# A change to a kernel

A Trainium2 kernel in raw Bass. Each change is traced through the code before it is run; then its result is given, and at the end why.

## The inputs

From the reference program:

~~~python
kernel_name = 'mk_adaln_d1_jaxref_r4_6be65d'
~~~

The reference program's inputs, by name, type and shape:

~~~text
L0_attn_x: float32 [2, 2048, 256]
L0_attn_Wq: float32 [256, 256]
L0_attn_Wk: float32 [256, 256]
L0_attn_Wv: float32 [256, 256]
L0_attn_Wo: float32 [256, 256]
L0_ffn_w1s: float32 [256, 1024]
L0_ffn_w2s: float32 [256, 1024]
L0_ffn_w3s: float32 [1024, 256]
L0_ffn_W1: float32 [8, 256, 1024]
L0_ffn_W2: float32 [8, 256, 1024]
L0_ffn_W3: float32 [8, 1024, 256]
L0_ffn_Wg: float32 [256, 8]
L0_c: float32 [2, 256]
L0_wmod: float32 [256, 1536]
~~~

## The kernel

This version passes the check below. Parts that the changes do not touch are left out, as marked.

~~~python
import concourse.bass as bass
from concourse import mybir
from contextlib import ExitStack
F32 = mybir.dt.float32
F32R = mybir.dt.float32r
BF16 = mybir.dt.bfloat16
F16 = mybir.dt.float16
I32 = mybir.dt.int32
U32 = mybir.dt.uint32
ALU = mybir.AluOpType
ACT = mybir.ActivationFunctionType
AX = mybir.AxisListType
ds = bass.ds
P = 128
B, S, D = 2, 2048, 256
T = B * S
KD = D // P
H, HD = 16, 16
F = 1024
KF = F // P
E = 8
CHUNKS = T // P
TILE = 256
SUB = TILE // P
STEPS = T // TILE
TILES_MAX = T // TILE + E
SORTED = (TILES_MAX + 1) * TILE
XROW = D + 2
EPS = 1e-5
MASKED = -1e30
RING = 3
QK_LOADS = 8
VROW = 50
VCOLS = 3 * HD + 1
PAIRS = H // 2
QUADS = H // 4
LOOPED = ((3, 15), (19, 28))
class OwnOrder:
    def __init__(self, eng, sem, passed=0):
        self.eng, self.sem, self.passed, self.n = eng, sem, passed, 0
    def __call__(self, ins):
        ins.then_inc(self.sem, 1)
        self.n += 1
    def wait(self):
        self.eng.wait_ge(self.sem, self.passed + self.n)
    def step(self, ins):
        self(ins)
        self.wait()
class Tensors:
    def __init__(self, nc, stack):
        self.nc, self.stack = nc, stack
    def sb(self, name, shape, dtype=F32):
        return self.stack.enter_context(self.nc.sbuf_tensor(name, shape, dtype))
    def ps(self, name, shape):
        return self.stack.enter_context(self.nc.psum_tensor(name, shape, F32))
    def sem(self, name):
        return self.stack.enter_context(self.nc.semaphore(name))
def rsqrt(nc, order, y, variance, v, t, g):
    n = y.shape[-1]
    order.step(nc.gpsimd.tensor_tensor(v, variance, g.eps[:, 0:n], ALU.add))
    order(nc.gpsimd.tensor_tensor(y, v, g.minus_half[:, 0:n], ALU.pow))
    order.step(nc.gpsimd.tensor_tensor(v, v, g.minus_half[:, 0:n], ALU.mult))
    order.step(nc.gpsimd.tensor_tensor(t, y, y, ALU.mult))
    order.step(nc.gpsimd.tensor_tensor(t, t, v, ALU.mult))
    order.step(nc.gpsimd.tensor_tensor(t, t, g.three_halves[:, 0:n], ALU.add))
    return nc.gpsimd.tensor_tensor(y, y, t, ALU.mult)
def apart(nc, g, cell=0):
    nc.vector.tensor_copy(g.scrap[:, cell:cell + 1], g.scrap[:, 1:2])
def apart_on_pool(nc, g, cell):
    return nc.gpsimd.tensor_tensor(g.scrap[:, cell:cell + 1], g.scrap[:, 1:2], g.scrap[:, 1:2], ALU.add)
def setup(nc, g, dram):
    with ExitStack() as stack:
# ... lines 73 to 78 left out
        zeros = g.zeros
# ... lines 80 to 83 left out
        silu_done, dve_own, pool_own, zeroed = (
            t.sem(n) for n in ("silu_done", "s_dve_own", "s_pool_own", "zeroed"))
        pad_out = g.pad_out
        with nc.Block() as block:
            @block.sync
            def _(sp):
# ... lines 90 to 101 left out
                sp.dma_start(dram["qk"].rearrange("a f t -> (a f) t")[:, 0:P].rearrange("(m p) t -> p m t", p=P),
                             zeros[:, 0:1, 0:P].broadcast_to([P, 8, P])).then_inc(pad_out, 16)
                sp.dma_start(dram["v"][0:P, :].rearrange("p (a b) -> p a b", a=2),
                             zeros[:, 0:2, 0:H * VROW // 4].rearrange("p a b -> p a b").bitcast(BF16)
# ... lines 106 to 135 left out
            @block.scalar
            def _(act):
                act.wait_ge(cond_in, 16)
                nc.scalar.activation(cond_e[:], cond[:], ACT.Exp, scale=-1.0).then_inc(act_done, 1)
                act.wait_ge(wq_in, 48)
                nc.scalar.activation(g.wqkv_hi[:, :, 0:D], wqkv[:, :, 0:D], ACT.Copy,
                                     scale=HD ** -0.5).then_inc(act_done, 1)
                nc.scalar.activation(g.wqkv_hi[:, :, D:3 * D], wqkv[:, :, D:3 * D], ACT.Copy).then_inc(act_done, 1)
            @block.vector
# ... lines 145 to 165 left out
            def _(pe):
                pe.wait_ge(silu_done, 1)
                pe.wait_ge(wmod_in, 16)
                for n in range(2 * KD):
                    for k in range(KD):
                        last = nc.tensor.matmul(col_ps[:, n * B:(n + 1) * B], wmod[:, k, n * P:(n + 1) * P],
                                                cond_silu[:, k, :], start=(k == 0), stop=(k == KD - 1))
                last.then_inc(col_done, 1)
def load_tokens(sp, g, dram, m, u):
    sp.dma_start(g.x[:, ds(m * SUB, SUB), 0:D],
                 dram["x"][ds(m * TILE, TILE), :].rearrange("(s p) d -> p s d", p=P)).then_inc(g.x_in[u], 16)
def project(nc, g, dram):
    with ExitStack() as stack:
        t = Tensors(nc, stack)
        xn = t.sb("xn", [P, 2, SUB, D])
# ... lines 181 to 186 left out
        mean_var = t.sb("mean_var", [P, 2, SUB, 2])
        newv = t.sb("newv", [P, 2, SUB])
        rstd = t.sb("rstd", [P, 2, SUB])
# ... lines 190 to 198 left out
        def steps(eng, body):
            with eng.Fori(0, STEPS // 2 - 2) as k:
                for u in range(2):
                    body(2 * k + u, u, k, None)
            for k in range(STEPS // 2 - 2, STEPS // 2):
                for u in range(2):
                    body(2 * k + u, u, k, 2 * k + u)
        def inside(n, ahead):
            return n is None or n + ahead < STEPS
        with nc.Block() as block:
# ... lines 209 to 232 left out
            def _(pool):
# ... lines 234 to 241 left out
                def find_rstd(m, u, passed):
                    order = OwnOrder(pool, s["pool_own"], passed)
                    pool.wait_ge(s["var_ready"], m + 1)
                    rsqrt(nc, order, rstd[:, u], mean_var[:, u, :, 1], newv[:, u], newt[:, u],
                          g).then_inc(s["rstd_ready"], 1)
                    return order.n
                per = 0
                for m in range(3):
                    per = find_rstd(m, m % 2, m * per)
                def body(n, u, k, last):
                    if inside(last, 3):
                        find_rstd(n + 3, 1 - u, (n + 3) * per)
                    pool.wait_ge(s["v_1"], n + 1)
                    for c in range(SUB):
                        last_ins = nc.gpsimd.tensor_tensor(
                            v_rows[:, u, c, :, 2 * HD:3 * HD], v_rest[:, c].rearrange("p (h d) -> p h d", h=H),
                            v_rows[:, u, c, :, HD:2 * HD], ALU.subtract)
                    last_ins.then_inc(s["v_split"], 1)
                steps(pool, body)
            @block.scalar
            def _(act):
                def evacuate_h(m, u, batch):
                    act.wait_ge(s["h_transposed"], m + 1)
                    for kd in range(KD):
                        sc = g.scale_a[:].rearrange("p b m -> p (b m)")[:, ds(batch * KD + kd, 1)]
                        sh = g.shift_a[:].rearrange("p b m -> p (b m)")[:, ds(batch * KD + kd, 1)]
                        nc.scalar.activation(h_t[:, u, kd], h_ps[:, kd], ACT.Identity, bias=sh, scale=sc)
                        last_ins = nc.scalar.activation(h_hi[:, u, kd], h_ps[:, kd], ACT.Identity, bias=sh, scale=sc)
                    last_ins.then_inc(s["hi_ready"], 1)
                for b in range(B):
                    act.wait_ge(s["rows_done"], b + 1)
                    nc.scalar.activation(g.gate_a[:, b, :], qk_ps[:, b, 0, 0:D], ACT.Copy)
                    nc.scalar.activation(g.shift_b[:, b, :], qk_ps[:, b, 0, D:2 * D], ACT.Copy)
# ... lines 275 to 278 left out
                def body(n, u, k, last):
                    if inside(last, 1):
                        evacuate_h(n + 1, 1 - u, (n + 1) // (STEPS // B))
                    act.wait_ge(s["qk_done"], n + 1)
                    act.wait_ge(qk_out[u], 16 * (k + 1))
                    for half in range(2):
                        last_ins = nc.scalar.activation(
                            qk[:, u, 0, 2 * half:2 * half + 2].rearrange("p m t -> p (m t)"),
                            qk_ps[:, u, half], ACT.Copy)
                    last_ins.then_inc(s["qk_hi"], 1)
                    act.wait_ge(s["v_done"], n + 1)
                    act.wait_ge(v_out[u], 16 * (k + 1))
                    nc.scalar.activation(v_rows[:, u, :, :, 0:HD], v_ps[:, u].rearrange("p c (h d) -> p c h d", h=H),
                                         ACT.Copy).then_inc(s["v_0"], 1)
                steps(act, body)
            @block.vector
            def _(dve):
                def take_stats(m, u, k, passed):
                    order = OwnOrder(dve, s["dve_own"], passed)
                    dve.wait_ge(x_in[u], 16 * (k + 1))
                    apart(nc, g)
                    for c in range(SUB):
                        order(nc.vector.bn_stats(stats[:, u, c], g.x[:, ds(m * SUB + c, 1), 0:D].rearrange("p a d -> p (a d)")))
                    order.wait()
                    apart(nc, g, cell=2)
                    for c in range(SUB):
                        last_ins = nc.vector.bn_aggr(mean_var[:, u, c], stats[:, u, c])
                    last_ins.then_inc(s["var_ready"], 1)
                    return order.n
                def normalise(m, u):
                    dve.wait_ge(s["rstd_ready"], m + 1)
                    for c in range(SUB):
                        last_ins = nc.vector.tensor_scalar(
                            xn[:, u, c], g.x[:, ds(m * SUB + c, 1), 0:D].rearrange("p a d -> p (a d)"),
                            mean_var[:, u, c, 0:1], rstd[:, u, c:c + 1], ALU.subtract, ALU.mult)
                    last_ins.then_inc(s["xn_ready"], 1)
                def rest_of_h(m, u):
                    dve.wait_ge(s["hi_ready"], m + 1)
                    nc.vector.tensor_tensor(h_lo[:, u], h_t[:, u], h_hi[:, u].bitcast(F32),
                                            ALU.subtract).then_inc(s["lo_ready"], 1)
                per = take_stats(0, 0, 0, 0)
                take_stats(1, 1, 0, per)
# ... lines 321 to 324 left out
                def body(n, u, k, last):
                    if inside(last, 1):
                        rest_of_h(n + 1, 1 - u)
                    if inside(last, 2):
                        dve.wait_ge(s["h_transposed"], n + 1)
                        normalise(n + 2, u)
                    if inside(last, 3):
                        take_stats(n + 3, 1 - u, k + 1 + u, (n + 3) * per)
                    dve.wait_ge(s["qk_hi"], n + 1)
                    for half in range(2):
                        last_ins = nc.vector.tensor_tensor(
                            qk[:, u, 1, 2 * half:2 * half + 2].rearrange("p m t -> p (m t)"), qk_ps[:, u, half],
                            qk[:, u, 0, 2 * half:2 * half + 2].rearrange("p m t -> p (m t)").bitcast(F32), ALU.subtract)
                    last_ins.then_inc(s["qk_split"], 1)
                    dve.wait_ge(s["v_0"], n + 1)
                    dve.wait_ge(s["v_split"], n + 2)
                    nc.vector.tensor_tensor(
                        v_rest[:].rearrange("p c (h d) -> p c h d", h=H),
                        v_ps[:, u].rearrange("p c (h d) -> p c h d", h=H), v_rows[:, u, :, :, 0:HD],
                        ALU.subtract).then_inc(s["v_rest_ready"], 1)
                    dve.wait_ge(s["v_rest_ready"], n + 3)
                    nc.vector.tensor_copy(v_rows[:, u, :, :, HD:2 * HD],
# ... lines 347 to 349 left out
            def _(pe):
                def transpose_h(m, u):
                    pe.wait_ge(s["xn_ready"], m + 1)
                    for kd in range(KD):
                        for c in range(SUB):
                            last_ins = nc.tensor.transpose(h_ps[:, kd, c * P:(c + 1) * P],
                                                           xn[:, u, c, kd * P:(kd + 1) * P], g.ident[:])
                    last_ins.then_inc(s["h_transposed"], 1)
                pe.wait_ge(g.wmod_rest_in, 16)
# ... lines 359 to 368 left out
                def body(n, u, k, last):
# ... lines 370 to 373 left out
                    for m in range(4):
                        products(nc, qk_ps[:, u, m // 2, (m % 2) * TILE:(m % 2 + 1) * TILE],
                                 [(g.wqkv_hi[:, kd, m * P:(m + 1) * P], g.wqkv_lo[:, kd, m * P:(m + 1) * P],
                                   h_hi[:, u, kd], h_lo[:, u, kd]) for kd in range(KD)], s["qk_done"] if m == 3 else None)
                    pe.wait_ge(s["v_rest_ready"], n + 1)
                    for c in range(SUB):
# ... lines 380 to 386 left out
def products(nc, out, operands, done):
    n = len(operands)
    for i, (l_hi, l_lo, r_hi, r_lo) in enumerate(operands):
        nc.tensor.matmul(out, l_lo, r_hi, start=(i == 0), stop=False)
        nc.tensor.matmul(out, l_hi, r_lo, start=False, stop=False)
        last = nc.tensor.matmul(out, l_hi, r_hi, start=False, stop=(i == n - 1))
    if done is not None:
        last.then_inc(done, 1)
    return last
def load_queries_and_keys(sp, g, dram, c, r):
    for part in range(4):
        rows = slice(part, P, 4)
        q = dram["qk"][part // 2, 0:D, ds(c * P + P, P)].rearrange("(h x) t -> x h t", x=2 * HD)
        k = dram["qk"][part % 2, D:2 * D, ds(c * P, 2 * P)].rearrange("(h x) t -> x h t", x=2 * HD)
        sp.dma_start(g.q_stack[rows, r].bitcast(F32), q).then_inc(g.qk_in[r], 16)
        sp.dma_start(g.k_stack[rows, r].bitcast(F32), k).then_inc(g.qk_in[r], 16)
def load_values(sp, g, dram, c, r):
    sp.dma_start(g.v_win[:, r], dram["v"][ds(c * P, 2 * P), :].rearrange("(w p) n -> p w n", p=P)
                 ).then_inc(g.v_in[r], 16)
def attend(nc, g, dram):
    with ExitStack() as stack:
        t = Tensors(nc, stack)
        q_stack, k_stack, v_win, qk_in, v_in = g.q_stack, g.k_stack, g.v_win, g.qk_in, g.v_in
        neg_max = t.sb("neg_max", [P, RING, 4])
        probs = t.sb("probs", [P, 2, 4, P])
        pt = t.sb("pt", [P, RING, 2, 4, P], F16)
        pt_prev = t.sb("pt_prev", [P, RING, 2, 4, P], F16)
        v_minus = t.sb("v_minus", [P, RING, H * VROW], BF16)
        wo_gated = t.sb("wo_gated", [P, B, KD, D])
        inverse = t.sb("inverse_sums", [P, 2, PAIRS])
        att_raw = t.sb("att_raw", [P, 2, PAIRS, HD])
        att = t.sb("att", [P, 2, PAIRS, HD])
        att_t = t.sb("att_t", [P, KD, P])
        stats = t.sb("stats2", [P, 6])
        mean_var = t.sb("mean_var2", [P, 2])
        newv = t.sb("newv2", [P, 1])
        rstd = t.sb("rstd2", [P, 1])
        newt = t.sb("newt2", [P, 1])
        xn = t.sb("xn2", [P, D])
        h = t.sb("h2", [P, RING, D])
        h_t = t.sb("h2_t", [P, KD, P])
        s_ps = t.ps("s_ps", [P, 2, 2, 512])
        pt_ps = t.ps("pt_ps", [P, 2, 512])
        o_ps = t.ps("o_ps", [P, 512])
        rows_ps = t.ps("rows_ps", [P, 512])
        h_out = [t.sem(f"h_out{r}") for r in range(RING)]
        zero_out, gates_own, wo_ready = t.sem("zero_out"), t.sem("gates_own"), t.sem("wo_ready")
        names = ("scored", "joined_ready", "max_ready", "exp_done", "p_transposed", "hi_done", "lo_done", "prev_done",
                 "pv_done", "v_minus_ready", "o_used", "att_ready", "att_transposed", "att_t_ready", "projected",
                 "x_ready", "stats_ready", "var_ready", "rstd_ready", "xn_ready", "h_ready", "h_transposed",
                 "h_t_ready", "logits_done", "logits_used", "pool_own")
        s = {n: t.sem("a_" + n) for n in names}
        last_n = QUADS * CHUNKS
        def chunks(body, eng):
            c = 0
            for first, after in LOOPED + ((CHUNKS + 3, None),):
                while c < first:
                    body(c, c % RING, c // RING, c // (CHUNKS // B))
                    c += 1
                if after is not None:
                    with eng.Fori(0, (after - first) // RING) as k:
                        for v in range(RING):
                            body(first + v + RING * k, (first + v) % RING, k + (first + v) // RING, first // (CHUNKS // B))
                    c = after
        def within(c, back=0, ahead=0):
            return not isinstance(c, int) or back <= c < CHUNKS + back - ahead
        def live(n):
            return not isinstance(n, int) or 0 <= n < last_n
        def flat(a):
            return a.rearrange("p a d -> p (a d)")
        def quad(p):
            return s_ps[:, p % 2].rearrange("p b (h w t) -> p (b h) w t", h=2, w=2)
        with nc.Block() as block:
            @block.sync
            def _(sp):
                for c in range(1, RING):
                    for u in range(2):
                        stores = 2 if c < RING - 1 else STEPS // 2 + 1
                        sp.wait_ge(g.qk_out[u], 16 * stores)
                        sp.wait_ge(g.v_out[u], 16 * stores)
# ... lines 467 to 469 left out
                def pad(name, width, c):
                    rows = dram[name].rearrange("(a s p) d -> p a s d", p=P, s=SUB)
                    sp.dma_start(rows[:, :, c], g.zeros[:, c:c + 1, 0:width].broadcast_to(
                        [P, SORTED // TILE, width])).then_inc(zero_out, 16)
                def body(c, r, turn, batch):
                    if within(c, ahead=RING):
                        sp.wait_ge(s["scored"], QUADS * (c + 1))
                        load_queries_and_keys(sp, g, dram, c + RING, r)
                    if within(c, ahead=RING - 1):
                        if not (isinstance(c, int) and c == 0):
                            sp.wait_ge(s["pv_done"], QUADS * c + 3)
                        load_values(sp, g, dram, c + RING - 1, (r + RING - 1) % RING)
                    if within(c, back=3):
                        sp.wait_ge(s["h_ready"], c - 2)
                        sp.dma_start(dram["h_rows"][ds((c - 3) * P, P), :], h[:, r, :]
                                     ).then_inc(h_out[r], 16)
                    if isinstance(c, int) and c < 2:
                        pad("h_sorted", D, c)
                    if isinstance(c, int) and CHUNKS - 3 <= c < CHUNKS - 1:
                        pad("x_sorted", XROW, c - (CHUNKS - 3))
                    if isinstance(c, int) and c == CHUNKS - 1:
                        load_weights(sp, g, dram["w1s"], dram["w2s"], dram["w3s"], g.shared_in)
                chunks(body, sp)
                for r in range(RING):
                    sp.wait_ge(h_out[r], 16 * ((CHUNKS - 1 - r) // RING + 2))
                sp.wait_ge(zero_out, 16 * 2 * SUB)
            @block.gpsimd
            def _(pool):
                for name, n in (("exp_done", 3), ("p_transposed", 2), ("lo_done", 2), ("pv_done", 3), ("o_used", 2),
                                ("att_transposed", 1), ("logits_used", 1)):
                    pool.sem_inc(s[name], n)
                for r in range(RING):
                    pool.sem_inc(h_out[r], 16)
                OWN = 8
                def select_prev(n, slot):
                    pool.wait_ge(s["lo_done"], n + 1 + 2)
                    pool.wait_ge(s["pv_done"], n + 1)
                    if not (isinstance(n, int) and n == 0):
                        pool.wait_ge(s["prev_done"], n)
                    apart_on_pool(nc, g, 6)
                    nc.gpsimd.affine_select(
                        out=pt_prev[:, slot].rearrange("p s h t -> p (s h) t"),
                        in_=pt[:, slot].rearrange("p s h t -> p (s h) t"),
                        compare_op=ALU.is_gt, fill=0.0, base=0, pattern=[[0, 8], [-1, P]],
                        channel_multiplier=1).then_inc(s["prev_done"], 1)
                def rstd_first(c):
                    order = OwnOrder(pool, s["pool_own"], OWN * (c - 2))
                    pool.wait_ge(s["var_ready"], c - 1)
                    order.step(nc.gpsimd.tensor_tensor(newv[:], mean_var[:, 1:2], g.eps[:, 0:1], ALU.add))
                    order(nc.gpsimd.tensor_tensor(rstd[:], newv[:], g.minus_half[:, 0:1], ALU.pow))
                    order.step(nc.gpsimd.tensor_tensor(newv[:], newv[:], g.minus_half[:, 0:1], ALU.mult))
                    assert order.n == 3
                def rstd_rest(c):
                    order = OwnOrder(pool, s["pool_own"], OWN * (c - 2) + 3)
                    order.step(nc.gpsimd.tensor_tensor(newt[:], rstd[:], rstd[:], ALU.mult))
                    order.step(nc.gpsimd.tensor_tensor(newt[:], newt[:], newv[:], ALU.mult))
                    order.step(nc.gpsimd.tensor_tensor(newt[:], newt[:], g.three_halves[:, 0:1], ALU.add))
                    order.step(nc.gpsimd.tensor_tensor(rstd[:], rstd[:], newt[:], ALU.mult))
                    pool.sem_inc(s["rstd_ready"], 1)
                    assert order.n == 4
                def modulate(c, r, turn, batch):
                    order = OwnOrder(pool, s["pool_own"], OWN * (c - 3) + 7)
                    pool.wait_ge(s["xn_ready"], c - 2)
                    apart_on_pool(nc, g, 4)
                    order.step(nc.gpsimd.tensor_tensor(xn[:], xn[:], g.scale_b[:, batch], ALU.mult))
                    pool.wait_ge(h_out[r], 16 * turn)
                    apart_on_pool(nc, g, 5)
                    nc.gpsimd.tensor_tensor(h[:, r], xn[:], g.shift_b[:, batch],
                                            ALU.add).then_inc(s["h_ready"], 1)
                    assert order.n == 1
                def body(c, r, turn, batch):
                    for p in range(QUADS):
                        k = QUADS * c + p
                        if live(k - 1):
                            select_prev(k - 1, (r + p + 2) % RING)
                        if p == 1 and within(c, back=3):
                            modulate(c, r, turn, (c - 3) // (CHUNKS // B) if isinstance(c, int) else batch)
                        if p == 2 and within(c, back=2):
                            rstd_first(c)
                        if p == 3 and within(c, back=2):
                            rstd_rest(c)
                chunks(body, pool)
            @block.scalar
            def _(act):
                def exps(n, p, slot):
                    act.wait_ge(s["max_ready"], n + 1)
                    act.wait_ge(s["p_transposed"], n + 1)
                    for i in range(4):
                        ins = nc.scalar.activation(probs[:, p % 2, i], quad(p)[:, i, 1],
                                                   ACT.Exp, bias=neg_max[:, slot, i:i + 1])
                    ins.then_inc(s["exp_done"], 1)
                exps(0, 0, 0)
                def body(c, r, turn, batch):
                    for p in range(QUADS):
                        k = QUADS * c + p
                        if live(k + 1):
                            exps(k + 1, p + 1, (r + p + 1) % RING)
                        if p == 1 and within(c):
                            act.wait_ge(v_in[r], 16 * (turn + 1))
                            act.wait_ge(s["pv_done"], QUADS * (c - RING + 1) + 3 if not isinstance(c, int) or c >= RING
                                        else 3)
                            nc.scalar.activation(v_minus[:, r], v_win[:, r, 1], ACT.Copy, scale=-1.0
                                                 ).then_inc(s["v_minus_ready"], 1)
                        if live(k):
                            act.wait_ge(s["p_transposed"], k + 1 + 2)
                            act.wait_ge(s["pv_done"], k + 1)
                            nc.scalar.activation(flat(pt[:, (r + p) % RING, 0]), pt_ps[:, p % 2],
                                                 ACT.Copy).then_inc(s["hi_done"], 1)
                        if p == 2 and within(c, back=3):
                            act.wait_ge(s["h_transposed"], c - 2)
                            nc.scalar.activation(h_t[:].rearrange("p k t -> p (k t)"), rows_ps[:, 0:D],
                                                 ACT.Copy).then_inc(s["h_t_ready"], 1)
                        if p == 3 and within(c, back=1):
                            act.wait_ge(s["att_transposed"], c + 1)
                            nc.scalar.activation(att_t[:].rearrange("p k t -> p (k t)"), rows_ps[:, 0:D],
                                                 ACT.Copy).then_inc(s["att_t_ready"], 1)
                chunks(body, act)
            @block.vector
            def _(dve):
                pick = g.pick[:].bitcast(U32).unsqueeze(1).broadcast_to([P, 4, P])
                def join(n, p):
                    windows = quad(p)
                    nc.vector.copy_predicated(windows[:, :, 1], pick, windows[:, :, 0]).then_inc(s["joined_ready"], 1)
                def row_max(n, p, slot):
                    dve.wait_ge(s["joined_ready"], n + 1)
                    dve.wait_ge(s["exp_done"], n + 1)
                    nc.vector.tensor_reduce(neg_max[:, slot, :], quad(p)[:, :, 1],
                                            AX.X, ALU.max, negate=True).then_inc(s["max_ready"], 1)
                def low(n, p, slot):
                    dve.wait_ge(s["hi_done"], n + 1)
                    nc.vector.tensor_tensor(flat(pt[:, slot, 1]), pt_ps[:, p % 2], flat(pt[:, slot, 0]),
                                            ALU.subtract).then_inc(s["lo_done"], 1)
                def sum_parts(c, half):
                    dve.wait_ge(s["pv_done"], QUADS * c + 2 * half + 2 + 3)
                    o = o_ps[:, 0:PAIRS * VROW].rearrange("p (h c) -> p h c", h=PAIRS)
                    nc.vector.tensor_reduce(
                        att_raw[:, half], o[:, :, 0:3 * HD].rearrange("p h (a d) -> p h d a", a=3), AX.X, ALU.add)
                    nc.vector.reciprocal(inverse[:, half], o[:, :, 3 * HD]).then_inc(s["o_used"], 1)
                def divide(c, half):
                    dve.wait_ge(s["o_used"], 2 * c + half + 1 + 2)
                    if half == 0:
                        dve.wait_ge(s["att_transposed"], c + 1)
                    nc.vector.tensor_tensor(
                        att[:, half], att_raw[:, half], inverse[:, half].unsqueeze(2).broadcast_to([P, PAIRS, HD]),
                        ALU.mult).then_inc(s["att_ready"], 1)
                def add_to_x(c):
                    x = flat(g.x[:, ds(c - 2, 1), 0:D])
                    dve.wait_ge(s["projected"], c - 1)
                    nc.vector.tensor_tensor(x, rows_ps[:, D:2 * D], x, ALU.add).then_inc(s["x_ready"], 1)
                def statistics(c):
                    dve.wait_ge(s["x_ready"], c - 1)
                    apart(nc, g)
                    nc.vector.bn_stats(stats[:], flat(g.x[:, ds(c - 2, 1), 0:D])).then_inc(s["stats_ready"], 1)
                def variance(c):
                    dve.wait_ge(s["stats_ready"], c - 1)
                    apart(nc, g, cell=2)
                    nc.vector.bn_aggr(mean_var[:], stats[:]).then_inc(s["var_ready"], 1)
                def normalise(c):
                    dve.wait_ge(s["rstd_ready"], c - 2)
                    if not (isinstance(c, int) and c == 3):
                        dve.wait_ge(s["h_ready"], c - 3)
                    nc.vector.tensor_scalar(xn[:], flat(g.x[:, ds(c - 3, 1), 0:D]), mean_var[:, 0:1], rstd[:],
                                            ALU.subtract, ALU.mult).then_inc(s["xn_ready"], 1)
                def keep_logits(c):
                    dve.wait_ge(s["logits_done"], c - 2)
                    nc.vector.tensor_copy(flat(g.logits[:, ds(c - 3, 1), :]), rows_ps[:, D:D + E]
                                          ).then_inc(s["logits_used"], 1)
                gates_order = OwnOrder(dve, gates_own)
                def bound_gate(rows, scratch):
                    order = gates_order
                    sign, size = (scratch[:, i * B * D:(i + 1) * B * D].rearrange("p (b d) -> p b d", b=B)
                                  for i in range(2))
                    order.step(nc.vector.tensor_scalar(sign, rows[:], 0.0, 2.0, ALU.is_ge, ALU.mult))
                    order.step(nc.vector.tensor_scalar(sign, sign, 1.0, None, ALU.subtract))
                    order.step(nc.vector.tensor_tensor(size, rows[:], sign, ALU.mult))
                    order.step(nc.vector.tensor_scalar(size, size, 0.25, None, ALU.max))
                    order.step(nc.vector.tensor_tensor(rows[:], size, sign, ALU.mult))
                for n in range(2):
                    dve.wait_ge(s["scored"], n + 1)
                    join(n, n)
                    row_max(n, n, n)
                bound_gate(g.gate_a, g.raw)
                for b in range(B):
                    wo_ins = nc.vector.tensor_tensor(wo_gated[:, b], g.wo[:], g.gate_a[:, b:b + 1, :].broadcast_to(
                        [P, KD, D]), ALU.mult)
                wo_ins.then_inc(wo_ready, 1)
                def body(c, r, turn, batch):
                    for p in range(QUADS):
                        k = QUADS * c + p
                        if p == 0 and within(c, back=1):
                            sum_parts(c - 1, 0)
                        if p == 2 and within(c, back=1):
                            sum_parts(c - 1, 1)
                        if live(k + 2):
                            dve.wait_ge(s["scored"], k + 3)
                        if live(k - 1):
                            low(k - 1, p + 1, (r + p + 2) % RING)
                        if p == 3 and within(c, back=3):
                            if isinstance(c, int) and c == CHUNKS + 2:
                                bound_gate(g.gate_b, probs[:].rearrange("p r i t -> p (r i t)"))
                                gates_order.step(nc.vector.tensor_tensor(g.gate_step[:], g.gate_b[:, 1, :],
                                                                         g.gate_b[:, 0, :], ALU.subtract))
                            keep_logits(c)
                        if live(k + 2):
                            join(k + 2, p)
                        if live(k + 2):
                            row_max(k + 2, p, (r + p + 2) % RING)
                        if p == 0 and within(c, back=3):
                            normalise(c)
                        if p == 0 and within(c, back=1):
                            divide(c - 1, 0)
                        if p == 1 and within(c, back=2):
                            add_to_x(c)
                            statistics(c)
                        if p == 2 and within(c, back=2):
                            variance(c)
                        if p == 2 and within(c, back=1):
                            divide(c - 1, 1)
                chunks(body, dve)
            @block.tensor
            def _(pe):
                def scores(n, p, r, turn, no_prev):
                    if p == 0:
                        pe.wait_ge(qk_in[r], 16 * QK_LOADS * (turn + 1))
                    if not (isinstance(n, int) and n < 2):
                        pe.wait_ge(s["exp_done"], n + 2)
                    for a in range(2):
                        if no_prev:
                            nc.tensor.matmul(s_ps[:, p % 2, a], g.identb[:], g.mask[:], start=True, stop=False)
                        rows = slice(a * P // 2, (a + 1) * P // 2)
                        for i in range(2):
                            ins = nc.tensor.matmul(s_ps[:, p % 2, a, i * 2 * P:(i + 1) * 2 * P],
                                                   q_stack[rows, r, 2 * p + i], k_stack[rows, r, 2 * p + i],
                                                   start=not no_prev, stop=(not no_prev or i == 1))
                    ins.then_inc(s["scored"], 1)
                def transpose_probs(n, p):
                    pe.wait_ge(s["exp_done"], n + 1 + 3)
                    pe.wait_ge(s["lo_done"], n + 1)
                    for i in range(4):
                        ins = nc.tensor.transpose(pt_ps[:, p % 2, i * P:(i + 1) * P], probs[:, p % 2, i], g.ident[:])
                    ins.then_inc(s["p_transposed"], 1)
# ... lines 711 to 731 left out
                def transpose_rows(rows, done):
                    for kd in range(KD):
                        ins = nc.tensor.transpose(rows_ps[:, kd * P:(kd + 1) * P], rows[:, kd * P:(kd + 1) * P],
                                                  g.ident[:])
                    ins.then_inc(s[done], 1)
                def multiply_rows(rows_t, w, n, done):
                    for kd in range(KD):
                        ins = nc.tensor.matmul(rows_ps[:, D:D + n], rows_t[:, kd], w(kd),
                                               start=(kd == 0), stop=(kd == KD - 1))
                    ins.then_inc(s[done], 1)
                for p in range(3):
                    scores(p, p, 0, 0, True)
                def body(c, r, turn, batch):
                    first, next_first = (isinstance(i, int) and i % (CHUNKS // B) == 0 for i in (c, c + 1))
                    for p in range(QUADS):
                        k = QUADS * c + p
                        if live(k):
                            transpose_probs(k, p)
                        if p == 3 and within(c, back=3):
                            pe.wait_ge(s["h_t_ready"], c - 2)
                            multiply_rows(h_t, lambda kd: g.wg[:, kd], E, "logits_done")
                        if live(k - 2):
                            if p < 2:
                                weigh(c - 1, k - 2, p + 2, (r + 2) % RING, (r + p + 1) % RING)
                            else:
                                weigh(c, k - 2, p - 2, r, (r + p + 1) % RING)
                        if p == 0 and within(c, back=2):
                            pe.wait_ge(s["att_t_ready"], c - 1)
                            pe.wait_ge(s["logits_used"], c - 1 if isinstance(c, int) and c < 3 else c - 2)
                            if isinstance(c, int) and c == 2:
                                pe.wait_ge(wo_ready, 1)
                            at = (c - 2) // (CHUNKS // B) if isinstance(c, int) else batch
                            multiply_rows(att_t, lambda kd: wo_gated[:, at, kd], D, "projected")
                        if p == 2 and within(c, back=3):
                            pe.wait_ge(s["h_ready"], c - 2)
                            if within(c, back=2):
                                pe.wait_ge(s["x_ready"], c - 1)
                            transpose_rows(h[:, r], "h_transposed")
                        if p == 0:
                            if live(k + 3):
                                scores(k + 3, 3, r, turn, first)
                        elif live(k + 3):
                            scores(k + 3, p - 1, (r + 1) % RING, turn + (r + 1) // RING, next_first)
                        if p == 3 and within(c, back=1):
                            pe.wait_ge(s["att_ready"], 2 * c)
                            if within(c, back=3):
                                pe.wait_ge(s["logits_used"], c - 1)
                            transpose_rows(att[:].rearrange("p a h d -> p (a h d)"), "att_transposed")
                chunks(body, pe)
def route(nc, g, dram):
    with ExitStack() as stack:
        t = Tensors(nc, stack)
        less_eight = t.sb("less_eight", [P, E])
        top = t.sb("top", [P, CHUNKS])
        onehot = t.sb("onehot", [P, CHUNKS, E])
        held = t.sb("held", [P, CHUNKS, E])
        counts = t.sb("counts", [P, CHUNKS, E])
        sums = t.sb("count_sums", [P, 2, CHUNKS // 2 + CHUNKS, E])
        whole = t.sb("whole", [P, E], I32)
# ... lines 791 to 797 left out
        with nc.Block() as block:
            @block.sync
            def _(sp):
                load_rows(sp, g, dram, "h_rows", 0)
            @block.scalar
            def _(act):
                for i in range(3):
                    act.wait_ge(g.shared_in, 48)
                    cols = slice(i * KD * F, (i + 1) * KD * F)
                    nc.scalar.activation(g.w_hi[:, 0, cols], g.raw[:, cols], ACT.Copy).then_inc(hi_done, 1)
            @block.gpsimd
            def _(pool):
# ... lines 810 to 819 left out
                for i in range(1, 3):
                    pool.wait_ge(hi_done, i + 1)
                    cols = slice(i * KD * F, (i + 1) * KD * F)
                    nc.gpsimd.tensor_tensor(g.w_lo[:, 0, cols], g.raw[:, cols], g.w_hi[:, 0, cols].bitcast(F32),
                                            ALU.subtract).then_inc(lo_done, 1)
                pool.wait_ge(lo_done, 2)
            @block.vector
            def _(dve):
                order = OwnOrder(dve, own)
                wide = [P, CHUNKS, E]
                order.step(nc.vector.tensor_reduce(top[:], g.logits[:], AX.X, ALU.max))
# ... lines 831 to 833 left out
                experts = less_eight[:].unsqueeze(1).broadcast_to(wide)
                order.step(nc.vector.tensor_tensor(held[:], onehot[:], experts, ALU.mult))
                order.step(nc.vector.tensor_reduce(top[:], held[:], AX.X, ALU.min))
                nc.vector.tensor_tensor(onehot[:], experts, top[:].unsqueeze(2).broadcast_to(wide),
                                        ALU.is_equal).then_inc(chosen, 1)
                dve.wait_ge(hi_done, 1)
                order(nc.vector.tensor_tensor(g.w_lo[:, 0, 0:KD * F], g.raw[:, 0:KD * F],
                                              g.w_hi[:, 0, 0:KD * F].bitcast(F32), ALU.subtract))
                dve.wait_ge(ranked, 1)
                flat = lambda a: a.rearrange("p c e -> p (c e)")
                order(nc.vector.tensor_copy(flat(counts[:]), count_ps[:, 0:CHUNKS * E]))
                C0, E0 = CHUNKS // 2, E // 2
                order.step(nc.vector.tensor_copy(flat(sums[:, 0, C0:]), count_ps[:, 0:CHUNKS * E]))
                now, d = 0, 1
                while d < CHUNKS:
# ... lines 849 to 864 left out
                order(nc.vector.tensor_scalar(bounds[:, 1:], tile_sums[:, at, E0:], float(STEPS), None, ALU.add))
                order.step(nc.vector.tensor_tensor(tiles[:], tile_sums[:, at, E0:], tiles[:], ALU.subtract))
                order(nc.vector.tensor_copy(g.bounds[:], bounds[:]))
                order(nc.vector.tensor_scalar(tiles[:], tiles[:], float(TILE), None, ALU.mult))
                order.step(nc.vector.tensor_tensor(sums[:, now, C0:], sums[:, now, C0:], counts[:], ALU.subtract))
                order.step(nc.vector.tensor_tensor(sums[:, now, C0:], sums[:, now, C0:],
# ... lines 871 to 877 left out
            def _(pe):
                pe.wait_ge(chosen, 1)
                pe.wait_ge(eight_ready, 2)
                flat = onehot[:].rearrange("p c e -> p (c e)")
                nc.tensor.matmul(rank_ps[:, 0:CHUNKS * E], g.before[:], flat, start=True, stop=True)
                nc.tensor.matmul(count_ps[:, 0:CHUNKS * E], g.ones[:], flat, start=True, stop=True).then_inc(ranked, 1)
def load_rows(sp, g, dram, source, at):
    sp.dma_start(g.rows[:], dram[source][ds(at, TILE), :].rearrange("(s p) d -> p s d", p=P)
                 ).then_inc(g.rows_in, 16)
def load_weights(eng, g, w1, w2, w3, done):
    for i, w in enumerate((w1, w2, w3)):
        n = w.shape[1]
        eng.dma_start(g.raw[:, i * KD * F:(i + 1) * KD * F].rearrange("p (k n) -> p k n", n=n),
                      w.rearrange("(k p) n -> p k n", p=P)).then_inc(done, 16)
PIECES = 8
PIECE = 3 * KD * F // PIECES
def experts(nc, g, dram):
    with ExitStack() as stack:
# ... lines 896 to 917 left out
        def tiles(eng, body, before=None):
# ... lines 919 to 922 left out
            def expert(e, slot, more):
                first = eng.value_load(g.bounds[0:1, ds(e, 1)], min_val=STEPS, max_val=STEPS + TILES_MAX - 1)
                end = eng.value_load(g.bounds[0:1, ds(e + 1, 1)], min_val=STEPS + 1, max_val=STEPS + TILES_MAX)
                if before:
                    before(e)
                body(first, slot, e + 1 if more else None, True, False)
                with eng.If(end > first + 1):
                    with eng.Fori(first + 1, end) as i:
                        body(i, slot, None, True, False)
# ... lines 932 to 936 left out
        def load_next_weights(pool, e):
            load_weights(pool, g, *(dram[n][ds(e, 1)].rearrange("a k n -> (a k) n") for n in ("W1", "W2", "W3")),
                         s["raw_in"])
        with nc.Block() as block:
# ... lines 941 to 962 left out
            def _(pool):
# ... lines 964 to 969 left out
                def scatter(name, index, rows, done):
                    for c in range(SUB):
                        nc.gpsimd.indirect_dma_start(
                            out=dram[name][:, :],
                            out_offset=bass.IndirectOffsetOnAxis(ap=index[:, c:c + 1], axis=0),
                            in_=rows[:, c, :], in_offset=None).then_inc(s[done], 16)
                def scatter_h(i):
                    if not (isinstance(i, int) and i == 0):
                        pool.wait_ge(s["scattered"], SUB * 16 * i)
                    pool.wait_ge(s["rows_in"], 16 * (i + 1))
                    apart_on_pool(nc, g, 2)
                    nc.gpsimd.tensor_copy(index_h[:], g.slots[:, ds(i * SUB, SUB)]).then_inc(s["index_h_ready"], 1)
                    pool.wait_ge(s["index_h_ready"], i + 1)
                    apart_on_pool(nc, g, 3)
                    scatter("h_sorted", index_h, rows, "scattered")
# ... lines 985 to 1007 left out
            @block.scalar
            def _(act):
                def evacuate_h(i):
                    act.wait_ge(s["h_transposed"], i + 1)
                    nc.scalar.activation(h_hi[:], h_ps[:], ACT.Copy).then_inc(s["h_hi_ready"], 1)
                def body(i, slot, nxt, routed, last):
                    def high(j):
                        act.wait_ge(s["mul_done"], KF * i + j + 1 + 4)
                        nc.scalar.activation(a_hi[:, j], a[:, j % 3], ACT.Copy).then_inc(s["a_hi_done"], 1)
                    for j in range(KF):
                        act.wait_ge(s["gu_done"], KF * i + j + 1)
                        act.wait_ge(s["mul_done"], KF * i + j - 1 + 4)
                        nc.scalar.activation(gelu[:, j % 2], gu_ps[:, j % 4, 0:TILE], ACT.Gelu).then_inc(s["gelu_done"], 1)
                        if j:
                            high(j - 1)
                        if nxt is not None:
                            if j == 0:
                                act.wait_ge(s["raw_in"], 48 * (nxt + 1))
                            cols = slice(j * PIECE, (j + 1) * PIECE)
                            nc.scalar.activation(g.w_hi[:, 1 - slot, cols], g.raw[:, cols],
# ... lines 1028 to 1033 left out
            def _(dve):
                def rest_of_h(i):
                    dve.wait_ge(s["h_hi_ready"], i + 1)
                    nc.vector.tensor_tensor(h_lo[:], h_ps[:], h_hi[:].bitcast(F32), ALU.subtract).then_inc(s["h_ready"], 1)
                def body(i, slot, nxt, routed, last):
                    def low(j):
                        dve.wait_ge(s["a_hi_done"], KF * i + j + 1)
                        nc.vector.tensor_tensor(a_lo[:, j], a[:, j % 3], a_hi[:, j].bitcast(F32),
                                                ALU.subtract).then_inc(s["a_ready"], 1)
                    for j in range(KF):
                        dve.wait_ge(s["gelu_done"], KF * i + j + 1)
                        dve.wait_ge(s["a_ready"], KF * i + j - 2 + 4)
                        nc.vector.tensor_tensor(a[:, j % 3], gelu[:, j % 2], gu_ps[:, j % 4, TILE:2 * TILE],
                                                ALU.mult).then_inc(s["mul_done"], 1)
                        if j:
                            low(j - 1)
# ... lines 1050 to 1085 left out
            def _(pe):
                def transpose_h(i):
                    pe.wait_ge(s["rows_in"], 16 * (i + 1))
                    for kd in range(KD):
                        for c in range(SUB):
                            ins = nc.tensor.transpose(h_ps[:, kd, c * P:(c + 1) * P], rows[:, c, kd * P:(kd + 1) * P],
                                                      g.ident[:])
                    ins.then_inc(s["h_transposed"], 1)
                def weights(slot, which, k, cols, n):
                    at = which * KD * F + k * n
                    cols = slice(at + cols.start, at + cols.stop)
                    return g.w_hi[:, slot, cols], g.w_lo[:, slot, cols]
                def body(i, slot, nxt, routed, last):
                    for j in range(KF):
                        if j == 0:
                            pe.wait_ge(s["h_ready"], i + 1)
                        pe.wait_ge(s["mul_done"], KF * i + j + 1)
                        cols = slice(j * P, (j + 1) * P)
# ... lines 1104 to 1122 left out
    def __init__(self, t):
        self.x = t.sb("x_res", [P, CHUNKS, XROW])
        self.ident = t.sb("ident", [P, P])
        self.eps = t.sb("eps", [P, SUB])
        self.minus_half = t.sb("minus_half", [P, SUB])
        self.three_halves = t.sb("three_halves", [P, SUB])
        self.logits = t.sb("logits", [P, CHUNKS, E])
        self.scrap = t.sb("scrap", [P, 8])
        self.gate_b = t.sb("gate_b", [P, B, D])
        self.raw = t.sb("w_raw", [P, 3 * KD * F])
        self.shared_in = t.sem("shared_in")
        self.gate_step = t.sb("gate_step", [P, D])
# ... lines 1135 to 1138 left out
        self.zeros = t.sb("zeros", [P, SUB, XROW])
# ... lines 1140 to 1161 left out
    def for_experts(self, t):
        self.slots = t.sb("slots", [P, CHUNKS], U32)
        self.bounds = t.sb("bounds", [P, E + 1], I32)
        self.w_hi = t.sb("w_hi", [P, 2, 3 * KD * F], F32R)
        self.w_lo = t.sb("w_lo", [P, 2, 3 * KD * F], F32R)
        self.rows = t.sb("rows", [P, SUB, D])
        self.rows_in = t.sem("rows_in")
        self.before = t.sb("before", [P, P])
        self.ones = t.sb("ones", [P, P])
def adaln_block(nc, dram, stages=9):
    for name, shape, dtype in (("qk", [2, 2 * D, T + P], F32), ("v", [T + P, H * VROW], BF16),
                               ("h_rows", [T, D], F32), ("h_sorted", [SORTED, D], F32),
                               ("x_sorted", [SORTED, XROW], F32)):
        dram[name] = nc.dram_tensor(name + "_scratch", shape, dtype, kind="Internal").ap()
# ... lines 1176 to 1187 left out
_INPUTS = {"x": "L0_attn_x", "wq": "L0_attn_Wq", "wk": "L0_attn_Wk", "wv": "L0_attn_Wv", "wo": "L0_attn_Wo",
           "w1s": "L0_ffn_w1s", "w2s": "L0_ffn_w2s", "w3s": "L0_ffn_w3s", "W1": "L0_ffn_W1", "W2": "L0_ffn_W2",
           "W3": "L0_ffn_W3", "wg": "L0_ffn_Wg", "c": "L0_c", "wmod": "L0_wmod"}
def kernel(**inputs):
# ... lines 1192 to 1197 left out
    for short, name in _INPUTS.items():
# ... lines 1199 to 1204 left out
        dram[short] = nc.dram_tensor("in_" + short, a.shape, mybir.dt.from_np(a.dtype), kind="ExternalInput").ap()
    dram["out"] = nc.dram_tensor("out_0_dram", (T + TILE, D), mybir.dt.float32, kind="ExternalOutput").ap()
# ... lines 1207 to 1210 left out
~~~

## The check

Each version is built for the chip and then run in the instruction-level simulator with its race detector on. The run must end, and the outputs must be finite and agree with the reference within bounds. A version can fail by a data race, a semaphore race, a deadlock, NaN or inf, wrong values, a read of memory that it has not written, or a refusal by the build. The simulator fills memory that was never written with NaN and refuses most reads of bytes that still belong to an earlier tile.

## Change 1, to the kernel above

~~~diff
--- before.py
+++ after.py
@@ -421,6 +421,7 @@
         mean_var = t.sb("mean_var2", [P, 2])
         newv = t.sb("newv2", [P, 1])
         rstd = t.sb("rstd2", [P, 1])
+        minus_mean = t.sb("minus_mean2", [P, 1])
         newt = t.sb("newt2", [P, 1])
         xn = t.sb("xn2", [P, D])
         h = t.sb("h2", [P, RING, D])
@@ -500,7 +501,7 @@
                     pool.sem_inc(s[name], n)
                 for r in range(RING):
                     pool.sem_inc(h_out[r], 16)
-                OWN = 8
+                OWN = 9
                 def select_prev(n, slot):
                     pool.wait_ge(s["lo_done"], n + 1 + 2)
                     pool.wait_ge(s["pv_done"], n + 1)
@@ -525,10 +526,12 @@
                     order.step(nc.gpsimd.tensor_tensor(newt[:], newt[:], newv[:], ALU.mult))
                     order.step(nc.gpsimd.tensor_tensor(newt[:], newt[:], g.three_halves[:, 0:1], ALU.add))
                     order.step(nc.gpsimd.tensor_tensor(rstd[:], rstd[:], newt[:], ALU.mult))
-                    pool.sem_inc(s["rstd_ready"], 1)
-                    assert order.n == 4
+                    order.step(nc.gpsimd.tensor_tensor(newv[:], mean_var[:, 0:1], rstd[:], ALU.mult))
+                    nc.gpsimd.tensor_tensor(minus_mean[:], g.zeros[:, 0, 0:1], newv[:], ALU.subtract
+                                            ).then_inc(s["rstd_ready"], 1)
+                    assert order.n == 5
                 def modulate(c, r, turn, batch):
-                    order = OwnOrder(pool, s["pool_own"], OWN * (c - 3) + 7)
+                    order = OwnOrder(pool, s["pool_own"], OWN * (c - 3) + 8)
                     pool.wait_ge(s["xn_ready"], c - 2)
                     apart_on_pool(nc, g, 4)
                     order.step(nc.gpsimd.tensor_tensor(xn[:], xn[:], g.scale_b[:, batch], ALU.mult))
@@ -570,6 +573,12 @@
                                         else 3)
                             nc.scalar.activation(v_minus[:, r], v_win[:, r, 1], ACT.Copy, scale=-1.0
                                                  ).then_inc(s["v_minus_ready"], 1)
+                        if p == 0 and within(c, back=3):
+                            act.wait_ge(s["rstd_ready"], c - 2)
+                            if not (isinstance(c, int) and c == 3):
+                                act.wait_ge(s["h_ready"], c - 3)
+                            nc.scalar.activation(xn[:], flat(g.x[:, ds(c - 3, 1), 0:D]), ACT.Identity,
+                                                 bias=minus_mean[:], scale=rstd[:]).then_inc(s["xn_ready"], 1)
                         if live(k):
                             act.wait_ge(s["p_transposed"], k + 1 + 2)
                             act.wait_ge(s["pv_done"], k + 1)
@@ -622,14 +631,10 @@
                     nc.vector.bn_stats(stats[:], flat(g.x[:, ds(c - 2, 1), 0:D])).then_inc(s["stats_ready"], 1)
                 def variance(c):
                     dve.wait_ge(s["stats_ready"], c - 1)
+                    if not (isinstance(c, int) and c == 2):
+                        dve.wait_ge(s["rstd_ready"], c - 2)
                     apart(nc, g, cell=2)
                     nc.vector.bn_aggr(mean_var[:], stats[:]).then_inc(s["var_ready"], 1)
-                def normalise(c):
-                    dve.wait_ge(s["rstd_ready"], c - 2)
-                    if not (isinstance(c, int) and c == 3):
-                        dve.wait_ge(s["h_ready"], c - 3)
-                    nc.vector.tensor_scalar(xn[:], flat(g.x[:, ds(c - 3, 1), 0:D]), mean_var[:, 0:1], rstd[:],
-                                            ALU.subtract, ALU.mult).then_inc(s["xn_ready"], 1)
                 def keep_logits(c):
                     dve.wait_ge(s["logits_done"], c - 2)
                     nc.vector.tensor_copy(flat(g.logits[:, ds(c - 3, 1), :]), rows_ps[:, D:D + E]
@@ -674,8 +679,6 @@
                             join(k + 2, p)
                         if live(k + 2):
                             row_max(k + 2, p, (r + p + 2) % RING)
-                        if p == 0 and within(c, back=3):
-                            normalise(c)
                         if p == 0 and within(c, back=1):
                             divide(c - 1, 0)
                         if p == 1 and within(c, back=2):
@@ -766,6 +769,8 @@
                             pe.wait_ge(s["h_ready"], c - 2)
                             if within(c, back=2):
                                 pe.wait_ge(s["x_ready"], c - 1)
+                            else:
+                                pe.wait_ge(s["logits_used"], c - 2)
                             transpose_rows(h[:, r], "h_transposed")
                         if p == 0:
                             if live(k + 3):
~~~

### Trace

1. Hunks in order.
 - `minus_mean2`, [P, 1] fp32, is added to SBUF.
 - `OWN` goes from 8 to 9.
 - `rstd_rest` gains a product into `newv` and a subtraction into `minus_mean`. The subtraction carries `rstd_ready` in place of `pool.sem_inc`. The assert becomes 5.
 - `modulate` starts from `+ 8`.
 - ScalarE gains, at p == 0, waits on `rstd_ready` and `h_ready`, then an Identity activation from `g.x` to `xn` with `xn_ready`.
 - `variance` gains a wait on `rstd_ready`; VectorE's `normalise` and its call go.
 - PE gains an `else` wait on `logits_used` before the `h` transpose into `rows_ps`.

2. `pool_own` counts. At c=2 `rstd_first` has passed=0 and reaches 3; `rstd_rest` has passed=3 and takes five steps to 8. At c=3 `modulate` has passed=9*0+8, waits for 9, and `rstd_first` has passed=9*1. At c=10 `modulate` starts from 71 and reaches 72=9*8, where `rstd_first` starts. At c=34 only `modulate` runs: 9*31+8=287, and `rstd_rest(33)` ended at 9*31+8=287. The counts agree. The final subtraction increments `rstd_ready`, not `pool_own`, so it is rightly outside the five.

3. Do the Pool operations see complete data? `order.step(... rstd ...)` waits before the product of `mean_var[:, 0:1]` and `rstd`, and that product is itself a step, so `newv` has landed before the subtraction. The `newv` it overwrites was last read by the `newt * newv` step, also waited. `mean_var` came with `var_ready`. `g.zeros[:, 0, 0:1]` is [P, 1] of a [P, SUB, XROW] tensor, which the setup block's DMAs already read as a source of zeros; the body of its fill is among the left-out lines, but attend's `pad` reads the same cells. Pool reads SBUF only.

4. The final subtraction has no own-semaphore wait. Can the next `rstd_first(c+1)` overwrite `newv` under it? `rstd_first(c+1)` waits `var_ready >= c`. That comes from `variance(c+1)`, which waits `rstd_ready >= c-1`, exactly the count of the subtraction at c (c=2 gives 1). For c=2 the new `if` skips only `variance(2)`; `variance(3)` waits for 1. Closed across the Q7 cores as well, since it is a completion semaphore.

5. `mean_var` overwrite. VectorE used to learn of Pool's reads in `normalise`. Now `variance(c)` waits `rstd_ready >= c-2`, the increment of `rstd_rest(c-1)`, which follows both the variance read and the new mean read. At c=3: 1; at c=33: 31, and `rstd_rest(32)` gives 31. ScalarE does not read `mean_var`.

6. `minus_mean` and `rstd` at ScalarE. At body c it waits `rstd_ready >= c-2`. At c=3 this is 1, given by `rstd_rest(2)`. The overwriting side is `rstd_first(c)` at p == 2 and `rstd_rest(c)` at p == 3. Pool ran `modulate(c)` at p == 1, which waits `xn_ready >= c-2`, the completion of this very activation. No overlap. `minus_mean` is written before its first read.

7. `xn`. Its write waits `h_ready >= c-3`, the second operation of `modulate(c-1)`, which is the last reader. The loop starts at c=3 with c as an expression, so the wait there is for 0 and passes. `xn_ready` goes up once for c=3..34, counts 1..32. The source `g.x` chunk c-3 was written by `add_to_x(c-1)`, and the chain `x_ready`, `stats_ready`, `var_ready`, `rstd_ready` orders it; the concurrent `add_to_x(c)` writes the next chunk.

8. Operand legality and values. The Trainium skill's ScalarE page gives `func(scale * in + bias)` with [128, 1] pointer operands; both are fp32 [P, 1]. x*rstd - mean*rstd equals (x-mean)*rstd to fp32 rounding. The sign is right: 0 minus `newv`. `project` already uses Identity with pointer bias and scale. `flat` and `within` are in scope.

9. What did the removed VectorE waits also cover? First `stats`: `statistics(c)` overwrites what `bn_aggr` of body c-1 read. It waits `x_ready >= c-1` from `add_to_x(c)`, issued after that `bn_aggr` on VectorE. The Trainium skill's PSUM page says the VectorE queue is strict FIFO, and the VectorE page says the next operation does not start until the pipe empties, so the earlier read is over.

10. Second, `rows_ps`, one bank. The old path from `keep_logits(c-1)` to the transpose of `h` ran through `normalise(c)`, `xn_ready` and `h_ready`. For c=3..33 PE still waits `x_ready >= c-1`, from `add_to_x(c)`, issued after `keep_logits(c-1)`. At c=34 `within(c, back=2)` is false, so the new wait asks `logits_used >= 32`. Pool's seed is 1 and `keep_logits(3)` makes 2, so `keep_logits(33)` makes 32. Exact. ScalarE's `h_t` copy follows `h_transposed` and so is behind it too.

11. Third, reuse of `h[:, r]`. `modulate(c+3)` rewrites the slot that PE read at body c. The old chain went through VectorE's `logits_done`. Now ScalarE waited `h_transposed >= c-2` for its `h_t` copy at body c, before the activation at body c+3 whose `xn_ready` Pool awaits. The store is covered by `h_out[r]`. Closed.

12. Deadlock. ScalarE at body c, p == 0 blocks on `rstd_rest(c-1)`, Pool's body c-1, p == 3. That needs `select_prev(4c-2)`, hence `low(4c-2)`, hence `hi_done` from ScalarE's body c-1, p == 2: already issued. VectorE's `scored >= 4c+2` there means `scores(4c+1)`, which needs `exp_done >= 4c+3`, exps up to 4c-1 with the seed 3: issued at the same p == 2. `h_ready >= c-3` is `modulate(c-1)` at p == 1. PE at body c-1, p == 2 needs that same `h_ready`, whose `xn_ready` ScalarE gave at p == 0. Nothing points forward.

13. The other new waits. `variance(c)` waits on the previous Pool body only. PE's `logits_used >= 32` needs `keep_logits(33)`, which needs `logits_done` from PE's body 33, p == 3, earlier on the queue. No cycle.

14. The tail. At c=34 `bound_gate` scribbles on `probs`; the last `low(127)` waited `hi_done`, which followed the last probability transposes, and ScalarE's new activation does not touch `probs`. `weigh` is partly left out, but neither its buffers nor its semaphores are altered. SBUF growth is one small column.

15. Weighing. No fault was found. The riskiest new access is the unwaited subtraction reading `newv`, with its neighbour `mean_var`; `dve.wait_ge(s["rstd_ready"], c - 2)` in `variance` closes both. The next is the last `h` transpose, closed by `pe.wait_ge(s["logits_used"], c - 2)`. The forecast is a pass.

Verdict before the run: it passes the check (chance of passing: 88 in 100).

### Result

The version passed the check. It also gave the right result on a Trainium2 chip.

## Why change 1 passed

A near version failed with a data race:

~~~text
PsumBankConflict: PSUM bank conflict (core 0): PE WRITE(rows_ps) and the earlier DVE READ(rows_ps) both use PSUM bank 7, partitions 0-31, and nothing orders them: the earlier instruction is DVE instruction #990 and engine PE is only synchronized with DVE instructions through #989.
Prior Instruction I-4646 : DVE TensorCopy wait:S[a_logits_done]>=31 out=[dt.float32@logits_set+240:[[256, 128], [1, 8]]] in=[dt.float32@rows_ps_set+256:[[512, 128], [1, 8]]]  update:S[a_logits_used]++1
[cut]
~~~

From that version to this one:

~~~diff
--- before.py
+++ after.py
@@ -770,4 +770,6 @@
                             if within(c, back=2):
                                 pe.wait_ge(s["x_ready"], c - 1)
+                            else:
+                                pe.wait_ge(s["logits_used"], c - 2)
                             transpose_rows(h[:, r], "h_transposed")
                         if p == 0:
~~~

The last body, c = 34, is where it could most easily have broken. `rows_ps` is one bank: `keep_logits(33)` reads columns from D on, and PE's transpose of `h` writes columns 0:D. Before the change, PE's wait on `h_ready` also covered that read, through `normalise(34)` on VectorE, `xn_ready` and `modulate`. With the normalisation on ScalarE, `h_ready` no longer says anything about VectorE's copy. For c = 3 to 33, `pe.wait_ge(s["x_ready"], c - 1)` still covers it, since `add_to_x(c)` follows `keep_logits(c-1)` on VectorE. At c = 34 `within(c, back=2)` is false, and the new `else` asks `logits_used` >= 32: seed 1 plus 31 copies, c = 3 to 33.

The near version lacks only that `else`. Its message names the DVE TensorCopy that waits `a_logits_done` >= 31 and writes at `logits_set+240`, chunk 30 of 8 floats, which is `keep_logits(33)`. PE was synchronised only through #989, one short of that copy, #990. The rule, from the message and the skill's PSUM page, is that two engines' accesses to one bank and quadrant need an order, even at disjoint columns.

The trace in hindsight. Step 10 decided it: the right bank, the right body and an exact count of 32, and the near version's message confirms the pair.

Step 9 is false in "the next operation does not start until the pipe empties". The skill's VectorE page adds that an operation that is not held starts earlier. What orders `statistics(c)` after the earlier `bn_aggr` is its wait on the completion of `add_to_x(c)`, queued behind that `bn_aggr`.

Step 3 leaned on the left-out fill of `g.zeros`; the pass settles that the cell was written. Step 14 left `weigh` unread. The pass also settles the deadlock question of steps 12 and 13 for the simulator, and the chip run gave the right result.

To carry over. When an operation moves to another engine, list what its old queue position ordered for third parties, here a PSUM bank's earlier reader, and test each replacement wait in the last trips, where a guard such as `within(c, back=2)` switches it off.
